# A change to a kernel

A Trainium2 kernel in raw Bass. Each change is traced through the code before it is run; then its result is given, and at the end why.

## The inputs

From the reference program:

~~~python
kernel_name = 'mk_adaln_ffn_d1_seqx_r4_96a314'
_drawn_inputs = setup_inputs
def setup_inputs(seed: int=0):
    np.random.seed(seed)
    _w = jnp.asarray
    def _rec_inputs():
        import jax
        import jax.numpy as jnp
        _rk = jax.random.key(seed)
        x = -7.109e-05 + 0.9999 * jax.random.normal(jax.random.fold_in(_rk, 1), (32, 64, 512), jnp.float32)
        _lenS = 64 - jax.random.randint(jax.random.fold_in(_rk, 7), (32,), 0, max(1, 64 // 4) + 1, jnp.int32)
        _lenS2 = 64 - jax.random.randint(jax.random.fold_in(_rk, 8), (32,), 0, max(1, 64 // 4) + 1, jnp.int32)
        itok_B_1_198 = jax.random.randint(jax.random.fold_in(_rk, 11), (32,), 1, 199, jnp.int32)
        return (x, itok_B_1_198)
    x, itok_B_1_198 = _rec_inputs()
    def _L0_cond_setup():
        import jax, jax.numpy as jnp
        import numpy as np
        B, C, T = (128, 64, 512)
        S, D = (200, 64)
        key = jax.random.key(seed)
        k1, k2, k3 = jax.random.split(key, 3)
        x = jax.random.normal(k1, (B, C, T), dtype=jnp.float32)
        conditions = jax.random.randint(k2, (B,), 0, S, dtype=jnp.int64)
        weights = jax.random.normal(k3, (S, C, D), dtype=jnp.float32) / jnp.sqrt(jnp.float32(C))
        return {'x': x, 'conditions': conditions, 'weights': weights}
    _L0_cond_all = _L0_cond_setup()
    _L0_cond_in = {k: v for k, v in _L0_cond_all.items() if k in ('weights',)}
    del _L0_cond_all
    def _L0_ffn_setup():
        import jax, jax.numpy as jnp
        import numpy as np
        NUM_EXPERTS = 8
        TOP_K = 2
        key = jax.random.key(seed)
        ks = jax.random.split(key, 7)
        B, S, H, I, E = (4, 512, 512, 512, NUM_EXPERTS)
        sc = 0.02
        return {'hidden_states': jax.random.normal(ks[0], (B, S, H), dtype=jnp.float32), 'gate_w': jax.random.normal(ks[1], (E, H), dtype=jnp.float32) * sc, 'gate_b': jax.random.normal(ks[2], (E,), dtype=jnp.float32) * sc, 'w1': jax.random.normal(ks[3], (E, 2 * I, H), dtype=jnp.float32) * sc, 'b1': jax.random.normal(ks[4], (E, 2 * I), dtype=jnp.float32) * sc, 'w2': jax.random.normal(ks[5], (E, H, I), dtype=jnp.float32) * sc, 'b2': jax.random.normal(ks[6], (E, H), dtype=jnp.float32) * sc}
    _L0_ffn_all = _L0_ffn_setup()
    _L0_ffn_in = {k: v for k, v in _L0_ffn_all.items() if k in ('gate_w', 'gate_b', 'w1', 'b1', 'w2', 'b2')}
    del _L0_ffn_all
    return {'x': x, 'itok_B_1_198': itok_B_1_198, 'L0_cond_weights': _L0_cond_in['weights'], 'L0_ffn_gate_w': _L0_ffn_in['gate_w'], 'L0_ffn_gate_b': _L0_ffn_in['gate_b'], 'L0_ffn_w1': _L0_ffn_in['w1'], 'L0_ffn_b1': _L0_ffn_in['b1'], 'L0_ffn_w2': _L0_ffn_in['w2'], 'L0_ffn_b2': _L0_ffn_in['b2']}
def setup_inputs(seed=0):
    import zlib
    import numpy as np
    out = dict(_drawn_inputs(seed))
    spreads = {}
    factors = {'L0_ffn_gate_b': 3.649, 'L0_ffn_b1': 8.0, 'L0_ffn_b2': 3.97}
    for name, (base, spread) in spreads.items():
        noise = np.random.default_rng([zlib.crc32(name.encode()), seed]).standard_normal(out[name].shape)
        drawn = base * np.exp(spread * noise) if base else spread * noise
        out[name] = jnp.asarray(drawn.astype(out[name].dtype))
    for name, factor in factors.items():
        out[name] = (out[name] * factor).astype(out[name].dtype)
    return out
~~~

## The kernel

This version passes the check below. Parts that the changes do not touch are left out, as marked.

~~~python
from contextlib import ExitStack
import concourse.bass as bass
from concourse import mybir
P = 128
ALU = mybir.AluOpType
ACT = mybir.ActivationFunctionType
F32 = mybir.dt.float32
F32R = mybir.dt.float32r
BF16 = mybir.dt.bfloat16
I32 = mybir.dt.int32
AX_X = mybir.AxisListType.X
RING = 2
B_RING = 3
CHUNKS = 6
FLOOR = -3.0e38
def adaln_moe_kernel(nc, x, cond, cond_w, gate_w, gate_b, ffn_w, ffn_b, cond_rows, x0_rows, out):
    TOKENS, H = x.shape
    B = cond.shape[0]
    C = TOKENS // B
    E = ffn_w.shape[0]
    K = H // P
    I = H
    NT = TOKENS // P
    SLOTS = (2 * TOKENS + E * (P - 1)) // P
    NS = SLOTS + 1
    NP = 2 * NT
    GLU, LIN, DOWN = 0, K * I, 2 * K * I
    WLEN = 2 * K * I + K * H
    BG, BL, BD = 0, I, 2 * I
    BLEN = 2 * I + H
    NX = 8
    TX = NT // NX
    NG = 4
    TG = NT // NG
    RANK_AT = 4
    NPT = 3
    LOADS = 16 * (CHUNKS + 1)
    assert B == 2 * NT and C == 64 and ffn_w.shape[2] == WLEN and ffn_b.shape[1] == BLEN
    with ExitStack() as ctx:
        def sb(name, shape, dt=F32):
            return ctx.enter_context(nc.sbuf_tensor(name, shape, dt))
        def psum(name, shape):
            return ctx.enter_context(nc.psum_tensor(name, shape, F32))
        def sem(name):
            return ctx.enter_context(nc.semaphore(name))
        ident = sb("ident", [P, P])
        before = sb("before", [P, P], BF16)
        ones = sb("ones", [P, P], BF16)
        row_id = sb("row_id", [P, P])
        slot_id = sb("slot_id", [P, NS])
# ... lines 51 to 78 left out
        base = sb("base", [P, E])
# ... lines 80 to 88 left out
        with ExitStack() as early:
            cond_mats = early.enter_context(nc.sbuf_tensor("cond_mats", [B, C * C], F32))
# ... lines 91 to 95 left out
        ends = sb("ends", [1, E])
        over = sb("over", [1, NS, E])
        ended = sb("ended", [1, NS])
        expert_of = sb("expert_of", [1, NS])
        expert_i = sb("expert_i", [1, NS], I32)
        wraps = sb("wraps", [1, 2, NS])
        second = sb("second", [1, E])
        lasts = sb("lasts", [1, E])
        at_second = sb("at_second", [1, NS, E - 1])
        M_W, M_TO, M_B, M_E, M_LIVE, M_SPLIT = range(6)
        meta = sb("meta", [1, NS, 6], I32)
        extra_i = sb("extra_i", [1, 1], I32)
        BI = sb("BI", [P, B_RING * BLEN])
        raw = sb("raw", [P, WLEN])
        with ExitStack() as early:
            early.enter_context(nc.sbuf_tensor("first_half", [P, 2 * WLEN], F32))
            x_sb = early.enter_context(nc.sbuf_tensor("x_sb", [P, NT, H], F32))
            with ExitStack() as first:
                x_hi = first.enter_context(nc.sbuf_tensor("x_hi", [P, NPT, K * P], F32R))
                x_lo = first.enter_context(nc.sbuf_tensor("x_lo", [P, NPT, K * P], F32R))
            slot_values = early.enter_context(nc.sbuf_tensor("slot_values", [P, NP, 3, NS], F32R))
        W = sb("W", [P, RING * 2 * WLEN], F32R)
        with ExitStack() as early:
            x0_sb = early.enter_context(nc.sbuf_tensor("x0_sb", [P, 2 * TG, H], F32))
# ... lines 120 to 146 left out
        s_x = [sem(f"s_x_part{n}") for n in range(NX)]
# ... lines 148 to 161 left out
        s_rows = [sem(f"s_rows{n}") for n in range(NG)]
        s_pad = sem("s_pad")
        s_init = sem("s_init")
# ... lines 165 to 174 left out
        s_meta = sem("s_meta")
        s_dve = sem("s_dve")
        s_pool = sem("s_pool")
        loaded = sem("loaded")
        gathered = sem("gathered")
        xT_made = sem("xT_made")
        xT_rounded = sem("xT_rounded")
        xT_ready = sem("xT_ready")
        split_hi = sem("split_hi")
        split_dve = sem("split_dve")
        split_pool = sem("split_pool")
        s_whole = sem("s_whole")
        glu_made = sem("glu_made")
        lin_made = sem("lin_made")
        g_ready = sem("g_ready")
# ... lines 190 to 192 left out
        yT_made = sem("yT_made")
        yT_rounded = sem("yT_rounded")
        yT_ready = sem("yT_ready")
        z_made = sem("z_made")
# ... lines 197 to 204 left out
        w_parts = ffn_w.rearrange("e p (c n) -> e p c n", c=CHUNKS)
        raw_parts = raw[:].rearrange("p (c n) -> p c n", c=CHUNKS)
        pairs = cond_rows.rearrange("(n two) (c d) -> two c n d", two=2, d=C)
        N_CONST = 12
        def field(eng, s, f, top):
            return eng.value_load(meta[0:1, bass.ds(s, 1), f], min_val=0, max_val=top)
        def place_of_w(eng, s):
            return field(eng, s, M_W, (RING - 1) * 2 * WLEN)
        def next_place_of_w(eng, s):
            return field(eng, s, M_TO, (RING - 1) * 2 * WLEN)
        def place_of_b(eng, s):
            return field(eng, s, M_B, (B_RING - 1) * BLEN)
        def slots_in_use(eng):
            return eng.value_load(extra_i[0:1, 0:1], min_val=0, max_val=SLOTS - NT) + NT
        def spread_values(eng, c):
            h = slice(c * NT, (c + 1) * NT)
            nas = [P, NT, 3, NS]
            return eng.tensor_tensor(slot_values[:, h, :, :], slot_hot[:, h, :].unsqueeze(2).to_broadcast(nas),
                                     values[:, h, :].unsqueeze(3).to_broadcast(nas), ALU.mult)
        block = ctx.enter_context(nc.Block())
        @block.sync
        def _(sp):
            sp.dma_start(cond_sb[:], cond).then_inc(s_cond, 16)
            for n in range(NX):
                sp.dma_start(x_sb[:, n * TX:(n + 1) * TX, :], x_t[:, n * TX:(n + 1) * TX, :]).then_inc(s_x[n], 16)
            sp.wait_ge(s_wg, 16)
            sp.dma_start(cond_rows, cond_mats[:]).then_inc(s_wr, 16)
            sp.wait_ge(s_wr, 16)
            sp.wait_ge(s_wz, 1)
            for half in range(2):
                rows = slice(half * C, (half + 1) * C)
                sp.dma_start(w_diag[rows, :, rows], pairs[half]).then_inc(s_wd, 16)
            for c in range(CHUNKS):
                sp.dma_start(raw_parts[:, c, :], w_parts[0, :, c, :]).then_inc(loaded, 16)
            sp.dma_start(BI[:, 0:BLEN], ffn_b[0].partition_broadcast(P)).then_inc(loaded, 16)
            for n in range(NG):
                sp.wait_ge(s_rows[n], 16)
            sp.wait_ge(gathered, 16)
            sp.dma_start(out_t, x_sb[:]).then_inc(s_init, 16)
            sp.dma_start(out[TOKENS:TOKENS + P, :], x_sb[:, 0, :]).then_inc(s_init, 16)
            sp.wait_ge(s_init, 32)
            for e in range(1, E):
                sp.wait_ge(split_dve, 2 * e - 1)
                sp.wait_ge(split_pool, e)
                at = (e % B_RING) * BLEN
                for c in range(CHUNKS):
                    sp.wait_ge(loaded, e * LOADS + 16 * c)
                    sp.dma_start(raw_parts[:, c, :], w_parts[e, :, c, :]).then_inc(loaded, 16)
                sp.wait_ge(loaded, e * LOADS + 16 * CHUNKS)
                sp.dma_start(BI[:, at:at + BLEN], ffn_b[e].partition_broadcast(P)).then_inc(loaded, 16)
            sp.wait_ge(loaded, LOADS * E)
        @block.gpsimd
        def _(pool):
            nc.gpsimd.memset(ident[:], 0.0).then_inc(s_pool, 1)
            nc.gpsimd.memset(ones[:], 1.0).then_inc(s_pool, 1)
            nc.gpsimd.memset(earlier[:], 1.0).then_inc(s_pool, 1)
            pool.wait_ge(s_pool, 3)
            nc.gpsimd.affine_select(out=ident[:], in_=ident[:], compare_op=ALU.not_equal, fill=1.0, base=0,
# ... lines 263 to 272 left out
            def iota(t, pattern, base=0, mult=0):
                nc.gpsimd.iota(t, pattern=pattern, base=base, channel_multiplier=mult,
                               allow_small_or_imprecise_dtypes=True).then_inc(s_const, 1)
# ... lines 276 to 278 left out
            iota(rev_id[:], [[-1, E]], base=E)
            iota(fill_id[:], [[P, NT]])
            iota(pad_id[:], [[0, 1]], base=TOKENS + 1, mult=1)
            pool.wait_ge(loaded, LOADS)
            for part in range(3):
                at = part * K * I
                nc.gpsimd.tensor_copy(W[:, at:at + K * I], raw[:, at:at + K * I]).then_inc(s_whole, 1)
            for part in range(3):
                at = part * K * I
                pool.wait_ge(s_whole, part + 1)
                last = nc.gpsimd.tensor_tensor(W[:, WLEN + at:WLEN + at + K * I], raw[:, at:at + K * I],
                                               W[:, at:at + K * I].bitcast(F32), ALU.subtract)
            last.then_inc(split_pool, 1)
            pool.wait_ge(s_slot_hot, 1)
            spread_values(nc.gpsimd, 1).then_inc(s_hot2, 1)
            pool.wait_ge(s_route, 1)
            for n in range(NG):
                pool.wait_ge(s_rows[n], 16)
            pool.wait_ge(s_pad, 16)
            def gather(s):
                nc.gpsimd.tensor_copy(gather_at[:], tokens[:, bass.ds(s, 1)]).then_inc(at_ready, 1)
            def scatter(s):
                nc.gpsimd.tensor_copy(scatter_at[:], tokens[:, bass.ds(s, 1)]).then_inc(at_ready, 1)
            def start_gather():
                nc.gpsimd.indirect_dma_start(
                    out=xg[:], out_offset=None, in_=x0_rows[:, :],
                    in_offset=bass.IndirectOffsetOnAxis(ap=gather_at[:, 0:1], axis=0)).then_inc(gathered, 16)
            def start_scatter():
                nc.gpsimd.indirect_dma_start(
                    out=out[:, :], out_offset=bass.IndirectOffsetOnAxis(ap=scatter_at[:, 0:1], axis=0),
                    in_=zw[:], in_offset=None, compute_op=ALU.add).then_inc(scattered, 16)
            def split_down(s):
                due = field(pool, s, M_SPLIT, 1)
                with pool.If(due):
                    to = next_place_of_w(pool, s)
                    pool.wait_ge(split_hi, field(pool, s, M_E, E - 1) * 3 + 3)
                    nc.gpsimd.tensor_tensor(W[:, bass.ds(to + (WLEN + DOWN), K * H)], raw[:, DOWN:DOWN + K * H],
                                            W[:, bass.ds(to + DOWN, K * H)].bitcast(F32), ALU.subtract).then_inc(split_pool, 1)
            for s in range(3):
                if s > 0:
                    pool.wait_ge(xT_made, s)
# ... lines 320 to 355 left out
        def _(act):
            act.dma_start(gw[:], gate_w).then_inc(s_gate, 16)
            act.dma_start(gb[:], gate_b.partition_broadcast(P)).then_inc(s_gate, 16)
            for i in range(NT):
                act.wait_ge(s_turn, i + 1)
                if i >= NPT:
                    act.wait_ge(s_gx, i - NPT + 1)
                nc.scalar.copy(x_hi[:, i % NPT, :], ps_turn[i % NPT][:]).then_inc(s_hi, 1)
            act.wait_ge(s_x[0], 16)
            act.dma_start(x0_rows[TOKENS:TOKENS + P, :], x_sb[:, 0, :]).then_inc(s_pad, 16)
            def exp_gap():
                act.wait_ge(s_gap, 1)
                nc.scalar.activation(egap[:], gap[:], ACT.Exp).then_inc(s_egap, 1)
                nc.scalar.activation(den_a[:], gap[:], ACT.Sigmoid)
# ... lines 370 to 380 left out
            def copy_xT(s_plus_1):
                act.wait_ge(xT_made, s_plus_1)
                nc.scalar.copy(xT_hi[:], ps_xT[:]).then_inc(xT_rounded, 1)
            def sigmoid(s_plus_1):
                act.wait_ge(g_ready, s_plus_1)
                nc.scalar.activation(sig[:], g[:], ACT.Sigmoid, scale=1.702).then_inc(sig_ready, 1)
            def copy_yT(s_plus_1):
                act.wait_ge(yT_made, s_plus_1)
                nc.scalar.copy(yT_hi[:], ps_yT[:]).then_inc(yT_rounded, 1)
            def round_part(to, at):
                nc.scalar.copy(W[:, bass.ds(to + at, K * I)], raw[:, at:at + K * I]).then_inc(split_hi, 1)
            def weigh(s, s_plus_1):
                act.wait_ge(zb_ready, s_plus_1)
                nc.scalar.mul(zw[:], zb[:], share_of[:, bass.ds(s, 1)]).then_inc(zw_ready, 1)
            act.wait_ge(s_route, 1)
            act.wait_ge(s_meta, 1)
            def due(s):
                return field(act, s, M_SPLIT, 1)
            copy_xT(1)
            sigmoid(1)
            act.wait_ge(lin_made, 1)
            copy_xT(2)
            with act.If(due(0)):
                to = next_place_of_w(act, 0)
                act.wait_ge(s_init, 32)
                act.wait_ge(loaded, field(act, 0, M_E, E - 1) * LOADS + 2 * LOADS)
                for at in (GLU, LIN, DOWN):
                    round_part(to, at)
            copy_yT(1)
            sigmoid(2)
            act.wait_ge(lin_made, 2)
            copy_xT(3)
            with act.If(due(1)):
                to = next_place_of_w(act, 1)
                act.wait_ge(s_init, 32)
                act.wait_ge(loaded, field(act, 1, M_E, E - 1) * LOADS + 2 * LOADS)
                for at in (GLU, LIN):
                    round_part(to, at)
                act.wait_ge(z_made, 1)
                round_part(to, DOWN)
            weigh(0, 1)
            with act.Fori(2, SLOTS) as s:
                live = field(act, s, M_LIVE, 1)
                with act.If(live):
                    with act.If(due(s)):
                        to = next_place_of_w(act, s)
                        act.wait_ge(loaded, field(act, s, M_E, E - 1) * LOADS + 2 * LOADS)
                        act.wait_ge(lin_made, s)
                        round_part(to, GLU)
                    act.wait_ge(z_made, s - 1)
                    copy_yT(s)
                    sigmoid(s + 1)
                    with act.If(due(s)):
                        round_part(next_place_of_w(act, s), LIN)
                    act.wait_ge(lin_made, s + 1)
                    copy_xT(s + 2)
                    with act.If(due(s)):
                        to = next_place_of_w(act, s)
                        act.wait_ge(z_made, s)
                        round_part(to, DOWN)
                    act.wait_ge(scattered, s * 16 - 16)
                    weigh(s - 1, s)
            n_slots = slots_in_use(act)
            act.wait_ge(z_made, n_slots - 1)
            copy_yT(n_slots)
            act.wait_ge(scattered, n_slots * 16 - 16)
            weigh(n_slots - 1, n_slots)
        @block.tensor
        def _(pe):
            pe.wait_ge(s_const, 1)
            pe.wait_ge(s_gws, 3)
            def turn(i):
                pe.wait_ge(s_x[i // TX], 16)
                if i >= NPT:
                    pe.wait_ge(s_lo, i - NPT + 1)
                for k in range(K):
                    last = nc.tensor.transpose(ps_turn[i % NPT][:, k * P:(k + 1) * P], x_sb[:, i, k * P:(k + 1) * P], ident[:])
                last.then_inc(s_turn, 1)
            def gate(i):
                pe.wait_ge(s_lo, i + 1)
                at = i * 2 * E
                for k in range(K):
                    part = slice(k * P, (k + 1) * P)
                    nc.tensor.matmul(ps_gate[:, at:at + 2 * E], x_hi[:, i % NPT, part],
                                     gw_split[:, k, :, :].rearrange("p a e -> p (a e)"), start=(k == 0), stop=False)
                    last = nc.tensor.matmul(ps_gate[:, at:at + E], x_lo[:, i % NPT, part], gw_split[:, k, 0, :],
                                            start=False, stop=(k == K - 1))
                last.then_inc(s_gx, 1)
# ... lines 469 to 478 left out
            def condition(i):
                if i >= 2:
                    pe.wait_ge(s_x0c, i - 1)
                nc.tensor.matmul(ps_x0[i % 2][:], w_diag[:, i, :], x_sb[:, i, :], start=True, stop=True).then_inc(s_x0, 1)
            def ranks():
                pe.wait_ge(s_mask, 1)
                nc.tensor.matmul(ps_rank[:], before[:], mask[:].rearrange("p n e -> p (n e)"), start=True, stop=False)
                for j in range(NT):
                    last = nc.tensor.matmul(ps_rank[:, (j + 1) * E:].rearrange("p (n e) -> p n e", e=E), ones[:],
                                            mask[:, j:j + 1, :].to_broadcast([P, NT - j, E]), start=False, stop=(j == NT - 1))
                last.then_inc(s_rank, 1)
# ... lines 490 to 501 left out
            def turn_x(rows16):
                pe.wait_ge(gathered, rows16)
                for k in range(K):
                    last = nc.tensor.transpose(ps_xT[:, k * P:(k + 1) * P], xg[:, k * P:(k + 1) * P], ident[:])
                last.then_inc(xT_made, 1)
            def turn_y(s_plus_1):
                pe.wait_ge(y_ready, s_plus_1)
                for k in range(K):
                    last = nc.tensor.transpose(ps_yT[:, k * P:(k + 1) * P], y[:, k * P:(k + 1) * P], ident[:])
                last.then_inc(yT_made, 1)
            def product(dst, hi, lo, w_at, at, done):
                for k in range(K):
                    part = slice(k * P, (k + 1) * P)
                    w_hi = W[:, bass.ds(w_at + (at + k * I), I)]
                    w_lo = W[:, bass.ds(w_at + (WLEN + at + k * I), I)]
                    nc.tensor.matmul(dst[:], hi[:, part], w_hi, start=(k == 0), stop=False)
                    nc.tensor.matmul(dst[:], hi[:, part], w_lo, start=False, stop=False)
                    last = nc.tensor.matmul(dst[:], lo[:, part], w_hi, start=False, stop=(k == K - 1))
                last.then_inc(done, 1)
            def expert_ready(s):
                number = field(pe, s, M_E, E - 1)
                pe.wait_ge(split_pool, number + 1)
                pe.wait_ge(split_dve, number * 2 + 1)
            turn_x(16)
            pe.wait_ge(s_meta, 1)
            pe.wait_ge(split_pool, 1)
            w_at = place_of_w(pe, 0)
            pe.wait_ge(xT_ready, 1)
            product(ps_glu, xT_hi, xT_lo, w_at, GLU, glu_made)
            product(ps_lin, xT_hi, xT_lo, w_at, LIN, lin_made)
            turn_x(32)
            w_at, last_at = place_of_w(pe, 1), place_of_w(pe, 0)
            expert_ready(1)
            pe.wait_ge(xT_ready, 2)
            pe.wait_ge(g_ready, 1)
            product(ps_glu, xT_hi, xT_lo, w_at, GLU, glu_made)
            turn_y(1)
            product(ps_lin, xT_hi, xT_lo, w_at, LIN, lin_made)
            turn_x(48)
            pe.wait_ge(yT_ready, 1)
            product(ps_z, yT_hi, yT_lo, last_at, DOWN, z_made)
            with pe.Fori(2, SLOTS) as s:
                live = field(pe, s, M_LIVE, 1)
                with pe.If(live):
                    w_at = place_of_w(pe, s)
                    expert_ready(s)
                    pe.wait_ge(xT_ready, s + 1)
                    pe.wait_ge(g_ready, s)
                    product(ps_glu, xT_hi, xT_lo, w_at, GLU, glu_made)
                    turn_y(s)
                    product(ps_lin, xT_hi, xT_lo, w_at, LIN, lin_made)
                    turn_x(s * 16 + 32)
                    last_at = place_of_w(pe, s - 1)
                    pe.wait_ge(yT_ready, s)
                    pe.wait_ge(zb_ready, s - 1)
                    product(ps_z, yT_hi, yT_lo, last_at, DOWN, z_made)
            n_slots = slots_in_use(pe)
            last_at = place_of_w(pe, n_slots - 1)
            turn_y(n_slots)
            pe.wait_ge(yT_ready, n_slots)
            pe.wait_ge(zb_ready, n_slots - 1)
            product(ps_z, yT_hi, yT_lo, last_at, DOWN, z_made)
        @block.vector
        def _(dve):
            v = nc.vector
            chain = [0]
            def link(ins):
                chain[0] += 1
                ins.then_inc(s_dve, 1)
                dve.wait_ge(s_dve, chain[0])
# ... lines 572 to 641 left out
                                 ends[:].unsqueeze(1).to_broadcast(ese), ALU.is_ge))
            link(v.tensor_reduce(ended[:], over[:], AX_X, ALU.add))
            link(v.tensor_scalar(expert_of[:], ended[:], float(E - 1), None, ALU.min))
            dve.wait_ge(s_tab, 1)
            link(v.tensor_copy(table[:].rearrange("p a s -> p (a s)"), ps_tab[:, 0:3 * NS]))
            link(v.tensor_scalar(fill[:], table[:, 0, :], 0.0, pad_id[:, 0:1], ALU.is_equal, ALU.mult))
            v.tensor_tensor(share_of[:], table[:, 1, :], table[:, 2, :], ALU.add)
            v.scalar_tensor_tensor(out=tokens[:], in0=table[:, 0, :], scalar=-1.0, in1=fill[:],
                                   op0=ALU.add, op1=ALU.add).then_inc(s_route, 1)
            link(v.tensor_scalar(second[:], base[0:1, :], 1.0, None, ALU.add))
            link(v.tensor_scalar(lasts[:], ends[:], -1.0, None, ALU.add))
            link(v.tensor_tensor(second[:], second[:], lasts[:], ALU.min))
            ese = [1, NS, E - 1]
            link(v.tensor_tensor(at_second[:], slot_id[0:1, :].unsqueeze(2).to_broadcast(ese),
                                 second[:, 0:E - 1].unsqueeze(1).to_broadcast(ese), ALU.is_equal))
            v.tensor_reduce(meta[:, :, M_SPLIT], at_second[:], AX_X, ALU.max)
            link(v.tensor_copy(expert_i[:], expert_of[:]))
            link(v.tensor_scalar(expert_i[:], expert_i[:], RING - 1, None, ALU.bitwise_and))
            v.tensor_scalar(meta[:, :, M_W], expert_i[:], float(2 * WLEN), None, ALU.mult)
            v.tensor_scalar(meta[:, :, M_TO], expert_i[:], float(-2 * WLEN), float(2 * WLEN), ALU.mult, ALU.add)
            link(v.tensor_scalar(wraps[:, 0, :], expert_of[:], float(B_RING), float(-B_RING), ALU.is_ge, ALU.mult))
            link(v.tensor_scalar(wraps[:, 1, :], expert_of[:], float(2 * B_RING), float(-B_RING), ALU.is_ge, ALU.mult))
            link(v.tensor_tensor(wraps[:, 0, :], wraps[:, 0, :], wraps[:, 1, :], ALU.add))
            link(v.tensor_tensor(wraps[:, 0, :], wraps[:, 0, :], expert_of[:], ALU.add))
            v.tensor_scalar(meta[:, :, M_B], wraps[:, 0, :], float(BLEN), None, ALU.mult)
            v.tensor_copy(meta[:, :, M_E], expert_of[:]).then_inc(split_dve, 1)
            v.tensor_scalar(meta[:, :, M_LIVE], ended[:], float(E), None, ALU.is_lt).then_inc(s_meta, 1)
            def glu(b_at, s_plus_1):
                dve.wait_ge(glu_made, s_plus_1)
                v.tensor_tensor(g[:], ps_glu[:], BI[:, bass.ds(b_at + BG, I)], ALU.add).then_inc(g_ready, 1)
            def linear(b_at, s_plus_1):
                dve.wait_ge(lin_made, s_plus_1)
                v.tensor_tensor(lin[:], ps_lin[:], BI[:, bass.ds(b_at + BL, I)], ALU.add).then_inc(part_ready, 1)
                dve.wait_ge(sig_ready, s_plus_1)
                v.tensor_tensor(gs[:], g[:], sig[:], ALU.mult).then_inc(part_ready, 1)
            def join(parts):
                dve.wait_ge(part_ready, parts)
                v.scalar_tensor_tensor(out=y[:], in0=lin[:], scalar=1.0, in1=gs[:],
                                       op0=ALU.add, op1=ALU.mult).then_inc(y_ready, 1)
            def low_xT(s_plus_1):
                dve.wait_ge(xT_rounded, s_plus_1)
                v.tensor_tensor(xT_lo[:], ps_xT[:], xT_hi[:].bitcast(F32), ALU.subtract).then_inc(xT_ready, 1)
            def low_yT(s_plus_1):
                dve.wait_ge(yT_rounded, s_plus_1)
                v.tensor_tensor(yT_lo[:], ps_yT[:], yT_hi[:].bitcast(F32), ALU.subtract).then_inc(yT_ready, 1)
            def down(b_at, s_plus_1):
                dve.wait_ge(z_made, s_plus_1)
                v.tensor_tensor(zb[:], ps_z[:], BI[:, bass.ds(b_at + BD, H)], ALU.add).then_inc(zb_ready, 1)
            def low_part(s, at, nth):
                due = field(dve, s, M_SPLIT, 1)
                with dve.If(due):
                    to = next_place_of_w(dve, s)
                    dve.wait_ge(split_hi, field(dve, s, M_E, E - 1) * 3 + nth)
                    v.tensor_tensor(W[:, bass.ds(to + (WLEN + at), K * I)], raw[:, at:at + K * I],
                                    W[:, bass.ds(to + at, K * I)].bitcast(F32), ALU.subtract).then_inc(split_dve, 1)
            low_xT(1)
            dve.wait_ge(s_meta, 1)
            b_at = place_of_b(dve, 0)
            glu(b_at, 1)
            linear(b_at, 1)
            low_xT(2)
            join(2)
            low_part(0, GLU, 1)
            low_part(0, LIN, 2)
            b_at, last_at = place_of_b(dve, 1), place_of_b(dve, 0)
            glu(b_at, 2)
            low_yT(1)
            linear(b_at, 2)
            low_xT(3)
            dve.wait_ge(yT_made, 1)
            join(4)
            low_part(1, GLU, 1)
            low_part(1, LIN, 2)
            down(last_at, 1)
            with dve.Fori(2, SLOTS) as s:
                live = field(dve, s, M_LIVE, 1)
                with dve.If(live):
                    b_at = place_of_b(dve, s)
                    last_at = place_of_b(dve, s - 1)
                    glu(b_at, s + 1)
                    low_yT(s)
                    low_part(s, GLU, 1)
                    linear(b_at, s + 1)
                    low_xT(s + 2)
                    join(s * 2 + 2)
                    low_part(s, LIN, 2)
                    dve.wait_ge(zw_ready, s - 1)
                    down(last_at, s)
            n_slots = slots_in_use(dve)
# ... lines 731 to 734 left out
def kernel(x, itok_B_1_198, L0_cond_weights, L0_ffn_gate_w, L0_ffn_gate_b, L0_ffn_w1, L0_ffn_b1, L0_ffn_w2, L0_ffn_b2):
# ... lines 736 to 738 left out
    B, C, H = x.shape
    E = L0_ffn_w1.shape[0]
    K = H // P
    def by_rows(w):
        w = np.asarray(w)
        return w.transpose(0, 2, 1).reshape(E, K, P, w.shape[1]).transpose(0, 2, 1, 3).reshape(E, P, K * w.shape[1])
# ... lines 745 to 756 left out
    ins = [nc.dram_tensor(n, a.shape, mybir.dt.from_np(a.dtype), kind="ExternalInput").ap() for n, a in arrays.items()]
    cond_rows = nc.dram_tensor("cond_rows", (B, C * C), F32, kind="Internal").ap()
    x0_rows = nc.dram_tensor("x0_rows", (B * C + P, H), F32, kind="Internal").ap()
    out = nc.dram_tensor("out", (B * C + P, H), F32, kind="ExternalOutput").ap()
# ... lines 761 to 764 left out
~~~

## The check

Each version is built for the chip and then run in the instruction-level simulator with its race detector on. The run must end, and the outputs must be finite and agree with the reference within bounds. A version can fail by a data race, a semaphore race, a deadlock, NaN or inf, wrong values, a read of memory that it has not written, or a refusal by the build. The simulator fills memory that was never written with NaN and refuses most reads of bytes that still belong to an earlier tile.

## Change 1, to the kernel above

~~~diff
--- before.py
+++ after.py
@@ -34,7 +34,10 @@
     TG = NT // NG
     RANK_AT = 4
     NPT = 3
-    LOADS = 16 * (CHUNKS + 1)
+    PIECE = WLEN // CHUNKS
+    A_LOADS = 16 * CHUNKS // 2
+    B_LOADS = 16 * CHUNKS // 2 + 16
+    DVE_START = 3
     assert B == 2 * NT and C == 64 and ffn_w.shape[2] == WLEN and ffn_b.shape[1] == BLEN
     with ExitStack() as ctx:
         def sb(name, shape, dt=F32):
@@ -99,11 +102,12 @@
         expert_of = sb("expert_of", [1, NS])
         expert_i = sb("expert_i", [1, NS], I32)
         wraps = sb("wraps", [1, 2, NS])
-        second = sb("second", [1, E])
         lasts = sb("lasts", [1, E])
-        at_second = sb("at_second", [1, NS, E - 1])
-        M_W, M_TO, M_B, M_E, M_LIVE, M_SPLIT = range(6)
-        meta = sb("meta", [1, NS, 6], I32)
+        turn_a = sb("turn_a", [1, E])
+        turn_b = sb("turn_b", [1, E])
+        at_turn = sb("at_turn", [1, NS, E - 1])
+        M_W, M_TO, M_B, M_E, M_FIRST, M_LIVE, M_SPLIT_A, M_SPLIT_B = range(8)
+        meta = sb("meta", [1, NS, 8], I32)
         extra_i = sb("extra_i", [1, 1], I32)
         BI = sb("BI", [P, B_RING * BLEN])
         raw = sb("raw", [P, WLEN])
@@ -175,7 +179,8 @@
         s_meta = sem("s_meta")
         s_dve = sem("s_dve")
         s_pool = sem("s_pool")
-        loaded = sem("loaded")
+        loaded_a = sem("loaded_a")
+        loaded_b = sem("loaded_b")
         gathered = sem("gathered")
         xT_made = sem("xT_made")
         xT_rounded = sem("xT_rounded")
@@ -183,7 +188,6 @@
         split_hi = sem("split_hi")
         split_dve = sem("split_dve")
         split_pool = sem("split_pool")
-        s_whole = sem("s_whole")
         glu_made = sem("glu_made")
         lin_made = sem("lin_made")
         g_ready = sem("g_ready")
@@ -234,25 +238,35 @@
             for half in range(2):
                 rows = slice(half * C, (half + 1) * C)
                 sp.dma_start(w_diag[rows, :, rows], pairs[half]).then_inc(s_wd, 16)
+            def load(e, c):
+                half, n, of = [(loaded_a, c, A_LOADS), (loaded_b, c - CHUNKS // 2, B_LOADS)][c >= CHUNKS // 2]
+                if e * of + n > 0:
+                    sp.wait_ge(half, e * of + n * 16)
+                sp.dma_start(raw_parts[:, c, :], w_parts[e, :, c, :]).then_inc(half, 16)
+            def load_biases(e):
+                at = (e % B_RING) * BLEN
+                sp.wait_ge(loaded_b, e * B_LOADS + B_LOADS - 16)
+                sp.dma_start(BI[:, at:at + BLEN], ffn_b[e].partition_broadcast(P)).then_inc(loaded_b, 16)
             for c in range(CHUNKS):
-                sp.dma_start(raw_parts[:, c, :], w_parts[0, :, c, :]).then_inc(loaded, 16)
-            sp.dma_start(BI[:, 0:BLEN], ffn_b[0].partition_broadcast(P)).then_inc(loaded, 16)
-            for n in range(NG):
-                sp.wait_ge(s_rows[n], 16)
-            sp.wait_ge(gathered, 16)
+                load(0, c)
+            load_biases(0)
+            for n in range(NX):
+                sp.wait_ge(s_x[n], 16)
             sp.dma_start(out_t, x_sb[:]).then_inc(s_init, 16)
             sp.dma_start(out[TOKENS:TOKENS + P, :], x_sb[:, 0, :]).then_inc(s_init, 16)
+            for e in range(1, E):
+                for c in range(CHUNKS):
+                    if e == 1:
+                        sp.wait_ge(split_pool, 2)
+                    elif c < 4:
+                        sp.wait_ge(split_dve, DVE_START + 4 * (e - 2) + c + 1)
+                    else:
+                        sp.wait_ge(split_pool, 2 * (e - 1) + c - 3)
+                    load(e, c)
+                load_biases(e)
+            sp.wait_ge(loaded_a, A_LOADS * E)
+            sp.wait_ge(loaded_b, B_LOADS * E)
             sp.wait_ge(s_init, 32)
-            for e in range(1, E):
-                sp.wait_ge(split_dve, 2 * e - 1)
-                sp.wait_ge(split_pool, e)
-                at = (e % B_RING) * BLEN
-                for c in range(CHUNKS):
-                    sp.wait_ge(loaded, e * LOADS + 16 * c)
-                    sp.dma_start(raw_parts[:, c, :], w_parts[e, :, c, :]).then_inc(loaded, 16)
-                sp.wait_ge(loaded, e * LOADS + 16 * CHUNKS)
-                sp.dma_start(BI[:, at:at + BLEN], ffn_b[e].partition_broadcast(P)).then_inc(loaded, 16)
-            sp.wait_ge(loaded, LOADS * E)
         @block.gpsimd
         def _(pool):
             nc.gpsimd.memset(ident[:], 0.0).then_inc(s_pool, 1)
@@ -279,16 +293,12 @@
             iota(rev_id[:], [[-1, E]], base=E)
             iota(fill_id[:], [[P, NT]])
             iota(pad_id[:], [[0, 1]], base=TOKENS + 1, mult=1)
-            pool.wait_ge(loaded, LOADS)
-            for part in range(3):
-                at = part * K * I
-                nc.gpsimd.tensor_copy(W[:, at:at + K * I], raw[:, at:at + K * I]).then_inc(s_whole, 1)
-            for part in range(3):
-                at = part * K * I
-                pool.wait_ge(s_whole, part + 1)
-                last = nc.gpsimd.tensor_tensor(W[:, WLEN + at:WLEN + at + K * I], raw[:, at:at + K * I],
-                                               W[:, at:at + K * I].bitcast(F32), ALU.subtract)
-            last.then_inc(split_pool, 1)
+            for c in range(CHUNKS):
+                at = c * PIECE
+                pool.wait_ge(split_hi, c + 1)
+                last = nc.gpsimd.tensor_tensor(W[:, WLEN + at:WLEN + at + PIECE], raw[:, at:at + PIECE],
+                                               W[:, at:at + PIECE].bitcast(F32), ALU.subtract)
+            last.then_inc(split_pool, 2)
             pool.wait_ge(s_slot_hot, 1)
             spread_values(nc.gpsimd, 1).then_inc(s_hot2, 1)
             pool.wait_ge(s_route, 1)
@@ -308,12 +318,15 @@
                     out=out[:, :], out_offset=bass.IndirectOffsetOnAxis(ap=scatter_at[:, 0:1], axis=0),
                     in_=zw[:], in_offset=None, compute_op=ALU.add).then_inc(scattered, 16)
             def split_down(s):
-                due = field(pool, s, M_SPLIT, 1)
+                due = field(pool, s, M_SPLIT_B, 1)
                 with pool.If(due):
                     to = next_place_of_w(pool, s)
-                    pool.wait_ge(split_hi, field(pool, s, M_E, E - 1) * 3 + 3)
-                    nc.gpsimd.tensor_tensor(W[:, bass.ds(to + (WLEN + DOWN), K * H)], raw[:, DOWN:DOWN + K * H],
-                                            W[:, bass.ds(to + DOWN, K * H)].bitcast(F32), ALU.subtract).then_inc(split_pool, 1)
+                    e = field(pool, s, M_E, E - 1)
+                    for c in (4, 5):
+                        pool.wait_ge(split_hi, e * CHUNKS + (CHUNKS + c + 1))
+                        nc.gpsimd.tensor_tensor(W[:, bass.ds(to + (WLEN + c * PIECE), PIECE)], raw[:, c * PIECE:(c + 1) * PIECE],
+                                                W[:, bass.ds(to + c * PIECE, PIECE)].bitcast(F32),
+                                                ALU.subtract).then_inc(split_pool, 1)
             for s in range(3):
                 if s > 0:
                     pool.wait_ge(xT_made, s)
@@ -361,6 +374,10 @@
                 if i >= NPT:
                     act.wait_ge(s_gx, i - NPT + 1)
                 nc.scalar.copy(x_hi[:, i % NPT, :], ps_turn[i % NPT][:]).then_inc(s_hi, 1)
+            act.wait_ge(loaded_a, A_LOADS)
+            act.wait_ge(loaded_b, B_LOADS)
+            for c in range(CHUNKS):
+                nc.scalar.copy(W[:, c * PIECE:(c + 1) * PIECE], raw[:, c * PIECE:(c + 1) * PIECE]).then_inc(split_hi, 1)
             act.wait_ge(s_x[0], 16)
             act.dma_start(x0_rows[TOKENS:TOKENS + P, :], x_sb[:, 0, :]).then_inc(s_pad, 16)
             def exp_gap():
@@ -387,57 +404,56 @@
             def copy_yT(s_plus_1):
                 act.wait_ge(yT_made, s_plus_1)
                 nc.scalar.copy(yT_hi[:], ps_yT[:]).then_inc(yT_rounded, 1)
-            def round_part(to, at):
-                nc.scalar.copy(W[:, bass.ds(to + at, K * I)], raw[:, at:at + K * I]).then_inc(split_hi, 1)
+            def round_chunk(s, flag, c):
+                due = field(act, s, flag, 1)
+                with act.If(due):
+                    to = next_place_of_w(act, s)
+                    if c == 0:
+                        act.wait_ge(loaded_a, field(act, s, M_E, E - 1) * A_LOADS + 2 * A_LOADS)
+                        if s is not zero:
+                            act.wait_ge(lin_made, s)
+                    if c == 3:
+                        act.wait_ge(loaded_b, field(act, s, M_E, E - 1) * B_LOADS + 2 * B_LOADS)
+                    if c == 4 and s is not zero:
+                        act.wait_ge(z_made, field(act, s, M_FIRST, SLOTS))
+                    act.wait_ge(s_init, 32)
+                    nc.scalar.copy(W[:, bass.ds(to + c * PIECE, PIECE)], raw[:, c * PIECE:(c + 1) * PIECE]).then_inc(split_hi, 1)
+            def round_chunks(s, n):
+                round_chunk(s, M_SPLIT_A, n)
+                round_chunk(s, M_SPLIT_B, CHUNKS // 2 + n)
             def weigh(s, s_plus_1):
                 act.wait_ge(zb_ready, s_plus_1)
                 nc.scalar.mul(zw[:], zb[:], share_of[:, bass.ds(s, 1)]).then_inc(zw_ready, 1)
             act.wait_ge(s_route, 1)
             act.wait_ge(s_meta, 1)
-            def due(s):
-                return field(act, s, M_SPLIT, 1)
+            zero, one = 0, 1
             copy_xT(1)
             sigmoid(1)
             act.wait_ge(lin_made, 1)
             copy_xT(2)
-            with act.If(due(0)):
-                to = next_place_of_w(act, 0)
-                act.wait_ge(s_init, 32)
-                act.wait_ge(loaded, field(act, 0, M_E, E - 1) * LOADS + 2 * LOADS)
-                for at in (GLU, LIN, DOWN):
-                    round_part(to, at)
+            for n in range(CHUNKS // 2):
+                round_chunk(zero, M_SPLIT_A, n)
+            for n in range(CHUNKS // 2):
+                round_chunk(zero, M_SPLIT_B, CHUNKS // 2 + n)
             copy_yT(1)
             sigmoid(2)
+            round_chunks(one, 0)
             act.wait_ge(lin_made, 2)
             copy_xT(3)
-            with act.If(due(1)):
-                to = next_place_of_w(act, 1)
-                act.wait_ge(s_init, 32)
-                act.wait_ge(loaded, field(act, 1, M_E, E - 1) * LOADS + 2 * LOADS)
-                for at in (GLU, LIN):
-                    round_part(to, at)
-                act.wait_ge(z_made, 1)
-                round_part(to, DOWN)
+            round_chunks(one, 1)
+            round_chunks(one, 2)
             weigh(0, 1)
             with act.Fori(2, SLOTS) as s:
                 live = field(act, s, M_LIVE, 1)
                 with act.If(live):
-                    with act.If(due(s)):
-                        to = next_place_of_w(act, s)
-                        act.wait_ge(loaded, field(act, s, M_E, E - 1) * LOADS + 2 * LOADS)
-                        act.wait_ge(lin_made, s)
-                        round_part(to, GLU)
+                    round_chunks(s, 0)
                     act.wait_ge(z_made, s - 1)
                     copy_yT(s)
                     sigmoid(s + 1)
-                    with act.If(due(s)):
-                        round_part(next_place_of_w(act, s), LIN)
+                    round_chunks(s, 1)
                     act.wait_ge(lin_made, s + 1)
                     copy_xT(s + 2)
-                    with act.If(due(s)):
-                        to = next_place_of_w(act, s)
-                        act.wait_ge(z_made, s)
-                        round_part(to, DOWN)
+                    round_chunks(s, 2)
                     act.wait_ge(scattered, s * 16 - 16)
                     weigh(s - 1, s)
             n_slots = slots_in_use(act)
@@ -518,24 +534,27 @@
                     nc.tensor.matmul(dst[:], hi[:, part], w_lo, start=False, stop=False)
                     last = nc.tensor.matmul(dst[:], lo[:, part], w_hi, start=False, stop=(k == K - 1))
                 last.then_inc(done, 1)
-            def expert_ready(s):
-                number = field(pe, s, M_E, E - 1)
-                pe.wait_ge(split_pool, number + 1)
-                pe.wait_ge(split_dve, number * 2 + 1)
+            def glu_ready(s):
+                pe.wait_ge(split_dve, field(pe, s, M_E, E - 1) * 4 + (DVE_START - 2))
+            def lin_ready(s):
+                pe.wait_ge(split_dve, field(pe, s, M_E, E - 1) * 4 + DVE_START)
+            def down_ready(s):
+                pe.wait_ge(split_pool, field(pe, s, M_E, E - 1) * 2 + 2)
             turn_x(16)
             pe.wait_ge(s_meta, 1)
-            pe.wait_ge(split_pool, 1)
+            pe.wait_ge(split_pool, 2)
             w_at = place_of_w(pe, 0)
             pe.wait_ge(xT_ready, 1)
             product(ps_glu, xT_hi, xT_lo, w_at, GLU, glu_made)
             product(ps_lin, xT_hi, xT_lo, w_at, LIN, lin_made)
             turn_x(32)
             w_at, last_at = place_of_w(pe, 1), place_of_w(pe, 0)
-            expert_ready(1)
+            glu_ready(1)
             pe.wait_ge(xT_ready, 2)
             pe.wait_ge(g_ready, 1)
             product(ps_glu, xT_hi, xT_lo, w_at, GLU, glu_made)
             turn_y(1)
+            lin_ready(1)
             product(ps_lin, xT_hi, xT_lo, w_at, LIN, lin_made)
             turn_x(48)
             pe.wait_ge(yT_ready, 1)
@@ -544,20 +563,23 @@
                 live = field(pe, s, M_LIVE, 1)
                 with pe.If(live):
                     w_at = place_of_w(pe, s)
-                    expert_ready(s)
+                    glu_ready(s)
                     pe.wait_ge(xT_ready, s + 1)
                     pe.wait_ge(g_ready, s)
                     product(ps_glu, xT_hi, xT_lo, w_at, GLU, glu_made)
                     turn_y(s)
+                    lin_ready(s)
                     product(ps_lin, xT_hi, xT_lo, w_at, LIN, lin_made)
                     turn_x(s * 16 + 32)
                     last_at = place_of_w(pe, s - 1)
+                    down_ready(s - 1)
                     pe.wait_ge(yT_ready, s)
                     pe.wait_ge(zb_ready, s - 1)
                     product(ps_z, yT_hi, yT_lo, last_at, DOWN, z_made)
             n_slots = slots_in_use(pe)
             last_at = place_of_w(pe, n_slots - 1)
             turn_y(n_slots)
+            down_ready(n_slots - 1)
             pe.wait_ge(yT_ready, n_slots)
             pe.wait_ge(zb_ready, n_slots - 1)
             product(ps_z, yT_hi, yT_lo, last_at, DOWN, z_made)
@@ -642,36 +664,47 @@
                                  ends[:].unsqueeze(1).to_broadcast(ese), ALU.is_ge))
             link(v.tensor_reduce(ended[:], over[:], AX_X, ALU.add))
             link(v.tensor_scalar(expert_of[:], ended[:], float(E - 1), None, ALU.min))
+            link(v.tensor_copy(expert_i[:], expert_of[:]))
+            link(v.tensor_scalar(expert_i[:], expert_i[:], RING - 1, None, ALU.bitwise_and))
+            v.tensor_scalar(meta[:, :, M_W], expert_i[:], float(2 * WLEN), None, ALU.mult)
+            v.tensor_scalar(meta[:, :, M_TO], expert_i[:], float(-2 * WLEN), float(2 * WLEN), ALU.mult, ALU.add)
+            v.tensor_tensor(over[:], over[:], ends[:].unsqueeze(1).to_broadcast(ese), ALU.mult)
+            v.tensor_scalar(wraps[:, 1, :], expert_of[:], float(2 * B_RING), float(-B_RING), ALU.is_ge, ALU.mult)
+            link(v.tensor_scalar(wraps[:, 0, :], expert_of[:], float(B_RING), float(-B_RING), ALU.is_ge, ALU.mult))
+            link(v.tensor_tensor(wraps[:, 0, :], wraps[:, 0, :], wraps[:, 1, :], ALU.add))
+            link(v.tensor_tensor(wraps[:, 0, :], wraps[:, 0, :], expert_of[:], ALU.add))
+            v.tensor_scalar(meta[:, :, M_B], wraps[:, 0, :], float(BLEN), None, ALU.mult)
+            v.tensor_copy(meta[:, :, M_E], expert_of[:])
+            v.tensor_scalar(meta[:, :, M_LIVE], ended[:], float(E), None, ALU.is_lt)
+            link(v.tensor_reduce(ended[:], over[:], AX_X, ALU.max))
+            v.tensor_scalar(meta[:, :, M_FIRST], ended[:], 1.0, None, ALU.max)
             dve.wait_ge(s_tab, 1)
             link(v.tensor_copy(table[:].rearrange("p a s -> p (a s)"), ps_tab[:, 0:3 * NS]))
             link(v.tensor_scalar(fill[:], table[:, 0, :], 0.0, pad_id[:, 0:1], ALU.is_equal, ALU.mult))
             v.tensor_tensor(share_of[:], table[:, 1, :], table[:, 2, :], ALU.add)
             v.scalar_tensor_tensor(out=tokens[:], in0=table[:, 0, :], scalar=-1.0, in1=fill[:],
                                    op0=ALU.add, op1=ALU.add).then_inc(s_route, 1)
-            link(v.tensor_scalar(second[:], base[0:1, :], 1.0, None, ALU.add))
             link(v.tensor_scalar(lasts[:], ends[:], -1.0, None, ALU.add))
-            link(v.tensor_tensor(second[:], second[:], lasts[:], ALU.min))
-            ese = [1, NS, E - 1]
-            link(v.tensor_tensor(at_second[:], slot_id[0:1, :].unsqueeze(2).to_broadcast(ese),
-                                 second[:, 0:E - 1].unsqueeze(1).to_broadcast(ese), ALU.is_equal))
-            v.tensor_reduce(meta[:, :, M_SPLIT], at_second[:], AX_X, ALU.max)
-            link(v.tensor_copy(expert_i[:], expert_of[:]))
-            link(v.tensor_scalar(expert_i[:], expert_i[:], RING - 1, None, ALU.bitwise_and))
-            v.tensor_scalar(meta[:, :, M_W], expert_i[:], float(2 * WLEN), None, ALU.mult)
-            v.tensor_scalar(meta[:, :, M_TO], expert_i[:], float(-2 * WLEN), float(2 * WLEN), ALU.mult, ALU.add)
-            link(v.tensor_scalar(wraps[:, 0, :], expert_of[:], float(B_RING), float(-B_RING), ALU.is_ge, ALU.mult))
-            link(v.tensor_scalar(wraps[:, 1, :], expert_of[:], float(2 * B_RING), float(-B_RING), ALU.is_ge, ALU.mult))
-            link(v.tensor_tensor(wraps[:, 0, :], wraps[:, 0, :], wraps[:, 1, :], ALU.add))
-            link(v.tensor_tensor(wraps[:, 0, :], wraps[:, 0, :], expert_of[:], ALU.add))
-            v.tensor_scalar(meta[:, :, M_B], wraps[:, 0, :], float(BLEN), None, ALU.mult)
-            v.tensor_copy(meta[:, :, M_E], expert_of[:]).then_inc(split_dve, 1)
-            v.tensor_scalar(meta[:, :, M_LIVE], ended[:], float(E), None, ALU.is_lt).then_inc(s_meta, 1)
+            link(v.tensor_scalar(turn_a[:], ends[:], -2.0, None, ALU.add))
+            link(v.tensor_tensor(turn_a[:], turn_a[:], base[0:1, :], ALU.max))
+            link(v.tensor_scalar(turn_b[:], base[0:1, :], 1.0, None, ALU.add))
+            link(v.tensor_tensor(turn_a[:], turn_a[:], turn_b[:], ALU.min))
+            link(v.tensor_scalar(turn_b[:], base[0:1, :], 2.0, None, ALU.add))
+            link(v.tensor_tensor(turn_b[:], turn_b[:], lasts[:], ALU.min))
+            esf = [1, NS, E - 1]
+            for turn_of, flag in ((turn_a, M_SPLIT_A), (turn_b, M_SPLIT_B)):
+                link(v.tensor_tensor(at_turn[:], slot_id[0:1, :].unsqueeze(2).to_broadcast(esf),
+                                     turn_of[:, 0:E - 1].unsqueeze(1).to_broadcast(esf), ALU.is_equal))
+                link(v.tensor_reduce(meta[:, :, flag], at_turn[:], AX_X, ALU.max))
+            v.memset(turn_a[:], 0.0).then_inc(s_meta, 1)
+            v.memset(turn_b[:], 0.0).then_inc(split_dve, DVE_START)
             def glu(b_at, s_plus_1):
                 dve.wait_ge(glu_made, s_plus_1)
                 v.tensor_tensor(g[:], ps_glu[:], BI[:, bass.ds(b_at + BG, I)], ALU.add).then_inc(g_ready, 1)
             def linear(b_at, s_plus_1):
                 dve.wait_ge(lin_made, s_plus_1)
                 v.tensor_tensor(lin[:], ps_lin[:], BI[:, bass.ds(b_at + BL, I)], ALU.add).then_inc(part_ready, 1)
+            def gate_g(s_plus_1):
                 dve.wait_ge(sig_ready, s_plus_1)
                 v.tensor_tensor(gs[:], g[:], sig[:], ALU.mult).then_inc(part_ready, 1)
             def join(parts):
@@ -687,31 +720,34 @@
             def down(b_at, s_plus_1):
                 dve.wait_ge(z_made, s_plus_1)
                 v.tensor_tensor(zb[:], ps_z[:], BI[:, bass.ds(b_at + BD, H)], ALU.add).then_inc(zb_ready, 1)
-            def low_part(s, at, nth):
-                due = field(dve, s, M_SPLIT, 1)
+            def low_chunks(s, flag, chunks):
+                due = field(dve, s, flag, 1)
                 with dve.If(due):
                     to = next_place_of_w(dve, s)
-                    dve.wait_ge(split_hi, field(dve, s, M_E, E - 1) * 3 + nth)
-                    v.tensor_tensor(W[:, bass.ds(to + (WLEN + at), K * I)], raw[:, at:at + K * I],
-                                    W[:, bass.ds(to + at, K * I)].bitcast(F32), ALU.subtract).then_inc(split_dve, 1)
+                    e = field(dve, s, M_E, E - 1)
+                    for c in chunks:
+                        dve.wait_ge(split_hi, e * CHUNKS + (CHUNKS + c + 1))
+                        v.tensor_tensor(W[:, bass.ds(to + (WLEN + c * PIECE), PIECE)], raw[:, c * PIECE:(c + 1) * PIECE],
+                                        W[:, bass.ds(to + c * PIECE, PIECE)].bitcast(F32), ALU.subtract).then_inc(split_dve, 1)
             low_xT(1)
             dve.wait_ge(s_meta, 1)
             b_at = place_of_b(dve, 0)
             glu(b_at, 1)
             linear(b_at, 1)
             low_xT(2)
+            gate_g(1)
             join(2)
-            low_part(0, GLU, 1)
-            low_part(0, LIN, 2)
+            low_chunks(0, M_SPLIT_A, (0, 1))
+            low_chunks(0, M_SPLIT_B, (2, 3))
             b_at, last_at = place_of_b(dve, 1), place_of_b(dve, 0)
             glu(b_at, 2)
             low_yT(1)
             linear(b_at, 2)
             low_xT(3)
-            dve.wait_ge(yT_made, 1)
+            gate_g(2)
             join(4)
-            low_part(1, GLU, 1)
-            low_part(1, LIN, 2)
+            low_chunks(1, M_SPLIT_A, (0, 1))
+            low_chunks(1, M_SPLIT_B, (2, 3))
             down(last_at, 1)
             with dve.Fori(2, SLOTS) as s:
                 live = field(dve, s, M_LIVE, 1)
@@ -720,11 +756,13 @@
                     last_at = place_of_b(dve, s - 1)
                     glu(b_at, s + 1)
                     low_yT(s)
-                    low_part(s, GLU, 1)
+                    low_chunks(s, M_SPLIT_A, (0,))
                     linear(b_at, s + 1)
                     low_xT(s + 2)
+                    gate_g(s + 1)
                     join(s * 2 + 2)
-                    low_part(s, LIN, 2)
+                    low_chunks(s, M_SPLIT_A, (1,))
+                    low_chunks(s, M_SPLIT_B, (2, 3))
                     dve.wait_ge(zw_ready, s - 1)
                     down(last_at, s)
             n_slots = slots_in_use(dve)
~~~

### Trace

1. Hunks in diff order.
 - Constants: `PIECE`, `A_LOADS`, `B_LOADS` and `DVE_START` replace `LOADS`.
 - Small tensors: `turn_a`, `turn_b` and `at_turn` replace `second` and `at_second`; `meta` goes from 6 to 8 columns.
 - Semaphores: `loaded` becomes `loaded_a` and `loaded_b`; `s_whole` goes.
 - SP: per-chunk loads into `raw`; the output initialisation moves before the gather.
 - Pool: expert 0's low parts after Act's rounding; `split_down` in two chunks.
 - Act: rounds expert 0 into `W`; `round_chunk` and `round_chunks` for later experts.
 - PE: `glu_ready`, `lin_ready` and `down_ready` replace `expert_ready`.
 - DVE: table code is reordered, `gate_g` is split from `linear`, `low_chunks` replaces `low_part`, and the `yT_made` wait is dropped.

2. Sizes. K=4, I=H=512, WLEN=6144, PIECE=1024. GLU is chunks 0,1; LIN is 2,3; DOWN is 4,5. A_LOADS=48, B_LOADS=64. TOKENS=2048, so SLOTS=5112//128=39 and NS=40. `meta` grows 320 bytes and the other rows by less than 100; small.

3. SP counts. `load(0,0)` and `load(0,3)` wait for nothing; each later load waits for its predecessor on its half. For e=1, `loaded_a` is awaited at 48, 64, 80 and `loaded_b` at 64, 80, 96, then the bias at 64+48=112, ending at 128. For e=7 the ends are 384 and 512, equal to the final waits. Each value has a single path.

4. Overwriting `raw`. Expert 0 releases all chunks by `split_pool` 2. Expert 1's DVE chunks move `split_dve` from 3 to 4..7; e=2, c=0 waits for 3+0+0+1=4 and c=3 for 7. Pool's chunks 4,5 give 3 and 4; e=2 waits for 2+4-3=3 and 2+5-3=4. For e=7, c=3: 3+20+4=27=3+4*6. Act has read the chunk first, since the subtractor waited on `split_hi`. Closed.

5. Expert 0. Act waits for `loaded_a` 48 and `loaded_b` 64, then copies six chunks. Pool waits for `split_hi` c+1 and subtracts; its last instruction adds 2. `W` half 0 overlays `first_half`, which is unnamed space, so the early write does not hit `x_sb`. PE waits for `split_pool` 2. Does Act's new wait form a cycle? SP reaches the loads after `s_wg`, `s_wr`, `s_wz`; the producers of `s_wg` and `s_wz` are in left-out lines, so that part cannot be decided.

6. Early output initialisation. It reads `x_sb` after every `s_x`. `W` half 1 overlays `x_sb`, `x_hi`, `x_lo` and `slot_values`. Does `s_init` still cover all readers, with the `s_rows` and `gathered` waits gone? Act's first half-1 write follows `copy_xT(1)`, hence `xT_made`, `gathered`, and Pool's waits on every `s_rows` and `s_pad`. Act has waited on `s_route`, which DVE sends after `s_tab`, the product that uses `slot_values`. `act.wait_ge(s_init, 32)` covers the two output DMAs. Scatter's own wait lies in left-out lines, but chunk 0 at slot 1 awaits `s_init` before `weigh(0, 1)` whenever expert 0 has at least two slots... With two slots A falls at slot 0, also before it.

7. Table. `turn_a = min(max(ends-2, base), base+1)`, `turn_b = min(base+2, ends-1)`. With five slots from 0: A at 1, B at 2. Two slots: A at base, B at base+1. One slot: both at base, and `round_chunks` would then issue 0,3,1,4,2,5 against counts that assume 0..5. Does that occur? Pairs number 4096 over 8 experts, about 512 each, or 4 to 5 slots. Router logits spread near 0.45 (0.02 times the square root of 512, for unit inputs) and biases near 0.07, so a one-slot expert (at most 128 pairs) is far off. It stays a weakness outside these inputs.

8. `M_FIRST`: `over` times `ends`, maximum along experts, is the first slot of the current expert, with floor 1. `M_LIVE` reads `ended` before the reduction overwrites it; DVE is strict FIFO. `over` is rewritten without a link, but three linked instructions stand before the reduction. `ended` is linked before `M_FIRST`. Both flag reductions are linked before the memset that increments `s_meta`, so PE, Act and DVE read whole rows. Pool's `meta` wait is in left-out lines.

9. `split_hi` values. Expert 1 for e=0: chunk c gives 7+c; DVE and Pool wait for 0*6+6+c+1. Same. For e=6, chunk 5 gives 48=36+12. Chunk 2 is rounded at A and subtracted by DVE at B, still count 9 for e=0.

10. Overwriting `W`. At s=base+1 chunk 0 waits for `lin_made` s, so every GLU and LIN product up to slot base is over, the previous expert's included; chunks 1 to 3 follow on Act's queue. Chunk 4 waits for `z_made` at `M_FIRST`, so the previous expert's last down product is over. Low parts follow through `split_hi`. Closed.

11. PE thresholds. `glu_ready`: 4e+1; expert e's chunk 1 yields 3+4(e-1)+2=4e+1. `lin_ready`: 4e+3, chunk 3's value. `down_ready`: 2e+2, chunk 5's value. At e=0 they are 1, 3, 2, met by the starting increments. The increments of 3 and 2 on compute instructions: the Trainium skill says compute semaphores go by 1, which leaves a small question of a build refusal. Each value comes from one completed instruction and no printed wait needs an intermediate one.

12. Biases. Loading expert e overwrites e-3's ring place. SP by then has seen all of e-1's splits, the last at `turn_b` of e-2. With at least two slots, DVE's `down` for e-3's last slot was in an earlier iteration than chunk 3. Closed for these counts.

13. DVE order. `linear` adds one and `gate_g` one, so `join(s*2+2)` still needs both. `linear` stays before `low_xT`, so `xT_ready` still tells PE that `ps_lin` was read. `sig` is rewritten only after the next `glu`, behind `gate_g`. The dropped `yT_made` wait: `low_yT(1)` awaits `yT_rounded` 1, which Act sends after `yT_made` 1, so `y` was consumed before `join(4)`.

14. Cycles. In iteration s DVE needs chunk 0 before `linear`; Act gives it at the top, needing only `lin_made` s. B's `loaded_b` depends on the previous expert's splits, done earlier. PE's next GLU needs chunk 1, subtracted after `join`. No circle.

15. The riskiest new access is Act's rounding into `W` half 1 over `x_sb` after the earlier output DMA; `act.wait_ge(s_init, 32)` together with `copy_xT(1)` closes it. What remains is the increments above 1, the left-out producers, and one-slot experts. A pass is the forecast.

Verdict before the run: it passes the check (chance of passing: 77 in 100).

### Result

The version failed with a data race.

~~~text
RaceCondition: Single-core race (core 0)
WRITE(ended) without proper synchronization with prior op READ(ended) which is DVE instruction #75, but this WRITE is only synchronized with DVE instructions through #72.
Prior Instruction I-2880 : DVE TensorScalarPtr out=[dt.int32@meta_set+5:[[320, 1], [8, 40]]] in=[dt.float32@ended_set:[[40, 1], [1, 40]], 8] op0=AluOpType.is_lt reverse0=False op1=AluOpType.bypass reverse1=False apply_transpose=False is_tensor_scalar_addr=False is_scalar_tensor_tensor=False is_tensor_tensor_scan=False negate_second_output=False 
Current Instruction I-2881 : DVE TensorReduce out=[dt.float32@ended_set:[[40, 1], [1, 40]]] in=[dt.float32@over_set:[[320, 1], [8, 40], [1, 8]]] op=AluOpType.max axis=AxisListType.X  update:S[s_dve]++1
~~~

## Trying a fix

Step 8 treated `M_LIVE` reading `ended` before the reduction as safe because DVE is strict FIFO. The message refutes that: READ(ended) is DVE #75, the `is_lt` into `meta_set+5`, while the `max` reduction I-2881 is synchronized only through #72. The `M_LIVE` read has to complete before that write, so it needs a link.

~~~diff
--- before.py
+++ after.py
@@ -676,5 +676,5 @@
             v.tensor_scalar(meta[:, :, M_B], wraps[:, 0, :], float(BLEN), None, ALU.mult)
             v.tensor_copy(meta[:, :, M_E], expert_of[:])
-            v.tensor_scalar(meta[:, :, M_LIVE], ended[:], float(E), None, ALU.is_lt)
+            link(v.tensor_scalar(meta[:, :, M_LIVE], ended[:], float(E), None, ALU.is_lt))
             link(v.tensor_reduce(ended[:], over[:], AX_X, ALU.max))
             v.tensor_scalar(meta[:, :, M_FIRST], ended[:], 1.0, None, ALU.max)
~~~

The added `s_dve` increment and wait put the end of the `M_LIVE` read ahead of the reduction. `over` was already behind three links, and the other rewritten table rows have links between use and reuse. `chain` counts the new link by itself, so the risk is small unless a left-out wait uses an absolute `s_dve` count. Larger is what the early stop hid: the weight pipeline, the increments of 2 and 3, and the earlier output DMA have not been confirmed by a run. Chance of passing: 77 in 100.

The patched version passed the check.

The pass confirms that completing the `M_LIVE` read before the reduction removes the race, and that the split pipeline and increments of 2 and 3 pass this check; the patched version was not run on a chip. It cures the fault and gives up only the overlap of the reduction with the unlinked instructions in front of it. Moving the `M_LIVE` line above the last `wraps` link would order it without an added wait.

## Why change 1 failed

The deciding rule comes from the message: on the DVE, too, a compute instruction's write after an earlier one's read needs a wait or an explicit drain between them that covers the completion of the read. `link` places its increment and wait after its own instruction, so the link around the reduction could not order the read in front of it. Before the change nothing printed overwrote `ended` after its one reduction.

The result does not show whether a chip would give wrong values here. The Trainium skill's VectorE page measures stale data for a same-engine read after a write, and describes the pipeline flush between ops as a start-to-start gap, not a data-visibility fence; the fault here is a write after a read.

The trace in hindsight. Step 8 went wrong: "`M_LIVE` reads `ended` before the reduction overwrites it; DVE is strict FIFO." It took queue order for completion order. The same step counted links for `over` and for `M_FIRST`, but not for the write of `ended`.

Step 7's order for a one-slot expert is stated too broadly, though it holds for later experts. `round_chunks` would give 0,3,1,4,2,5 for slots from 1 on, but at slot 0 the code issues all A chunks and then all B chunks, so 0 to 5 in order. The one-slot weakness for later experts, not run, is untouched by the repair, so the patched version still has it.

Step 14 says that Act gives chunk 0 "needing only `lin_made` s". `round_chunk` also waits there for `loaded_a` and `s_init`. These add no circle: the load of that half waits for splits of the previous expert, and the output DMAs wait only for the `x_sb` loads and what stands before them on SP's queue.

Step 11's doubt about increments of 3 and 2 is answered for the checker: the patched version keeps them. That settles nothing about the chip.

To carry over. When a change in raw Bass reuses a tensor as the destination of a compute instruction, find the last reader of its old value on each engine, the writing engine included, and check that a wait or an explicit drain which covers that reader's completion stands before the new write; for a compute instruction's write after an earlier one's read on the DVE, issue order alone does not satisfy the race detector.
